# A change to a kernel

A Trainium2 kernel in raw Bass for eight cores. Each change is traced through the code before it is run; then its result is given, and at the end why.

## The inputs

From the reference program:

~~~python
kernel_name = 'mk_conv_preact_d2_conv_nchw2048_r2_bb03f7'
~~~

The reference program's inputs, by name, type and shape, before any split over the cores:

~~~text
x: float32 [4, 1024, 32, 32]
L0_conv_w_hw: float32 [32, 32, 1, 1]
L0_conv_b_hw: float32 [32]
L0_conv_gn_w: float32 [32]
L0_conv_gn_b: float32 [32]
L0_conv_w_b1: float32 [32, 32, 3, 3]
L0_conv_b_b1: float32 [32]
L0_conv_a_b1: float32 [1]
L0_conv_w_b2: float32 [32, 32, 3, 3]
L0_conv_b_b2: float32 [32]
L0_conv_a_b2: float32 [1]
L0_conv_w_cat: float32 [32, 64, 1, 1]
L0_conv_b_cat: float32 [32]
L1_conv_w_hw: float32 [32, 32, 1, 1]
L1_conv_b_hw: float32 [32]
L1_conv_gn_w: float32 [32]
L1_conv_gn_b: float32 [32]
L1_conv_w_b1: float32 [32, 32, 3, 3]
L1_conv_b_b1: float32 [32]
L1_conv_a_b1: float32 [1]
L1_conv_w_b2: float32 [32, 32, 3, 3]
L1_conv_b_b2: float32 [32]
L1_conv_a_b2: float32 [1]
L1_conv_w_cat: float32 [32, 64, 1, 1]
L1_conv_b_cat: float32 [32]
~~~

## The kernel

This version passes the check below. Parts that the changes do not touch are left out, as marked.

~~~python
from contextlib import ExitStack
import numpy as np
import concourse.bass as bass
from concourse import mybir
from concourse.alu_op_type import AluOpType as ALU
ACT = mybir.ActivationFunctionType
F32 = mybir.dt.float32
F16 = mybir.dt.float16
BF16 = mybir.dt.bfloat16
I32 = mybir.dt.int32
AX = mybir.AxisListType
CORES = 8
P = 128
B, CH, H, W = 4, 1024, 32, 32
CG = 32
G = P // CG
NPIX = H * W
TILES = B * CH // P // CORES
EPS = 1e-5
LAYERS = 2
LAST = LAYERS * TILES - 1
GX = 256
SHIFTS = (-1, 0, 1, 3)
PITCH = W + 2
LEAD = 2
SLOTS = H + 1
PADDED = LEAD + SLOTS * PITCH + 2
CONV_BASE = (0, -1)
CONV_DX = ((-1, 0, 1), (-2, 0, 2))
CONV_BLOCKS = ((0, 1, 2, None), (0, None, 1, 2))
HALF = NPIX // 2
HROWS = H // 2
VEC = ("b_hw", "gn_w", "gn_b", "b_b1", "b_b2", "b_cat", "a_b1", "a_b2")
NV = len(VEC)
C_CONV = NV
N_SMALL = C_CONV + 2 * 3 * CG
C_CATN = 0
C_CATT = 2 * P
N_CAT = 4 * P
REPS = 3
HLS = 3
class Inst:
    def __init__(self, n):
        self.n = n
    def __add__(self, d):
        return Inst(self.n + d)
    def __sub__(self, d):
        return Inst(self.n - d)
    @property
    def live(self):
        return 0 <= self.n <= LAST
    @property
    def layer(self):
        return self.n // TILES
    @property
    def parity(self):
        return self.n % 2
    @property
    def tile(self):
        return self.n % TILES
    @property
    def before(self):
        return Inst(self.n - TILES)
    @property
    def after(self):
        return Inst(self.n + TILES)
    def done(self, per=1):
        return (self.n + 1) * per
    @property
    def whole(self):
        return [(self.n + 1, slice(0, NPIX))]
    @property
    def parts(self):
        if self.n < LAST:
            return self.whole
        return [(self.n + 1 + i, slice(i * HALF, (i + 1) * HALF)) for i in range(2)]
def half(stage, i):
    def on_half(n):
        stage(n, n.parts[i:i + 1])
    return on_half
def run_steps(prologue, order, epilogue):
    ahead = set()
    for stage, n in prologue:
        stage(Inst(n))
        ahead.add((stage, n))
    for n in range(LAST):
        for stage, offset in order:
            if Inst(n + offset).live and (stage, n + offset) not in ahead:
                stage(Inst(n + offset))
    for stage, offset in epilogue:
        stage(Inst(LAST + offset))
def build(nc, x_in, par_in, hw_in, cat_in, out):
    with ExitStack() as ctx:
        def sb(name, shape, dt=F32):
            return ctx.enter_context(nc.sbuf_tensor(name, shape, dt))
        def psum(name, shape):
            return ctx.enter_context(nc.psum_tensor(name, shape, F32))
        sems = {}
        def sem(name):
            if name not in sems:
                sems[name] = ctx.enter_context(nc.semaphore(name))
            return sems[name]
# ... lines 103 to 108 left out
        single = {name: sb(name, [P, LAYERS])
                  for name in ("negbmax", "e11", "e11sum", "x11", "k0", "half_b_hw", "gn_w_n", "gn_w_v", "v12",
                               "least_v", "size_v", "small_v", "v_base", "vs_base", "vs_base_r", "whole_v",
                               "per_share", "half_tanh")}
        def col(name, la, k=None):
            return single[name][:, la:la + 1] if k is None else pair[name][:, la, k:k + 1]
        wscaled = sb("wscaled", [P, LAYERS, 2, 3 * CG])
# ... lines 116 to 122 left out
        nums = sb("nums", [P, 5])
# ... lines 124 to 153 left out
        SM = {}
        def sm(name, n, width=1):
            if name not in SM:
                SM[name] = (sum(w for _, w in SM.values()), width)
            at, w = SM[name]
            assert at + w <= 48
            return small[:, n.n % 4, at:at + w]
# ... lines 161 to 165 left out
        hps = psum("hps", [P, 512])
        LARGEST, LARGEST_CAT, SHARES = slice(0, 2 * LAYERS), slice(4, 4 + LAYERS), slice(8, 8 + 2 * LAYERS)
        HW_OUT = slice(0, 2 * H)
        MEAN, VAR, LOGIT, KAPPA = slice(0, 1), slice(4, 5), slice(8, 9), slice(12, 13)
        MOMENTS = slice(VAR.start, VAR.start + 2)
        def weights_bank(n):
            return zps[0] if n.n == LAST else wps
        def sum_of(n):
            return pre[0] if n.n == LAST else wsum
        def share_bank(n):
            return sps if n.n == LAST else hps
        def img(ap):
            return ap.rearrange("p (h w) -> p h w", w=W)
        def need(eng, name, n, per=1):
            if n.live:
                eng.wait_ge(sem(name), n.done(per))
        def sum_x(n):
            return sm("mom", n, 2)[:, 0:1]
        def sum_sq(n):
            return sm("mom", n, 2)[:, 1:2]
        def need_sums(eng, n):
            if n.layer == 0:
                need(eng, "sx", n)
            else:
                need(eng, "xnew", n.before)
        COPIES = [(g, s) for s in range(len(SHIFTS)) for g in range(G)]
        FIRST_BLOCKS = G * (len(SHIFTS) - 1)
        def need_first_blocks(eng, n):
            eng.wait_ge(sem(f"rep{n.n % REPS}"), 16 * (n.n // REPS + 1) * FIRST_BLOCKS)
        def need_last_block(eng, n):
            eng.wait_ge(sem(f"rep_last{n.n % REPS}"), 16 * (n.n // REPS + 1) * G)
        def x_of(n):
            return xin[n.tile] if n.layer == 0 else xmid[n.tile]
        FIRST_HALVES = [(f"load0_{i}", slice(i * HALF, (i + 1) * HALF)) for i in range(2)]
        def need_x(eng, n):
            if n.layer == 0:
                for name in (s for s, _ in FIRST_HALVES) if n.n == 0 else (f"load{n.tile}",):
                    eng.wait_ge(sem(name), 16)
            else:
                need(eng, "xnew", n.before)
        def replicate(eng, n):
            need(eng, "l", n)
            need(eng, "z2", n - REPS)
            eng.wait_ge(sem("pads"), HLS + 2 * REPS)
            src, dst = hl[n.n % HLS], rep[n.n % REPS]
            for g, s in COPIES:
                shift = SHIFTS[s]
                r0 = max(0, shift - 1)
                r1 = min(H, H + shift)
                at = LEAD + (r0 - shift + 1) * PITCH
                size = (r1 - r0) * PITCH
                eng.dma_start(
                    dst[s * CG:(s + 1) * CG, g, :, at:at + size],
                    src[g * CG:(g + 1) * CG, :, r0 * PITCH:r0 * PITCH + size],
                ).then_inc(sem(f"rep_last{n.n % REPS}" if s == len(SHIFTS) - 1 else f"rep{n.n % REPS}"), 16)
        block = ctx.enter_context(nc.Block())
        @block.sync
        def _(sp):
            for half_sem, at in FIRST_HALVES:
                sp.dma_start(xin[0][:, at], x_in[0][:, at]).then_inc(sem(half_sem), 16)
            sp.dma_start(par[:], par_in).then_inc(sem("par"), 16)
            def load(n):
                sp.dma_start(xin[n.tile][:], x_in[n.tile]).then_inc(sem(f"load{n.tile}"), 16)
            def load_hw(n):
                sp.dma_start(w_hw[:], hw_in).then_inc(sem("w_hw"), 16)
            def load_cat(n):
                sp.dma_start(w_cat[:], cat_in).then_inc(sem("w_cat"), 16)
            def replicate_all(n):
                replicate(sp, n)
            def store(n):
                if n.layer == 1:
                    for i, (count, at) in enumerate(n.parts):
                        if n.n == LAST - 1:
                            sp.wait_ge(sem("fin_pool"), 1)
                        else:
                            sp.wait_ge(sem("fin"), count - TILES - (n.n == LAST))
                        sp.dma_start(out[n.tile][:, at], yout[n.tile][:, at]).then_inc(sem(f"store{n.tile}_{i}"), 16)
            run_steps([(load, 1), (load_hw, 0), (load, 2), (load_cat, 0), (load, 3), (replicate_all, 0), (replicate_all, 1)],
                      [(replicate_all, 2), (store, -2)],
                      [(store, -2), (store, -1), (store, 0)])
            for n in range(TILES, LAST + 1):
                for i, _ in enumerate(Inst(n).parts):
                    sp.wait_ge(sem(f"store{n % TILES}_{i}"), 16)
        @block.gpsimd
        def _(pool):
            g = nc.gpsimd
            chain = [0]
            def then(ins):
                chain[0] += 1
                ins.then_inc(sem("setup_pool"), 1)
                pool.wait_ge(sem("setup_pool"), chain[0])
            then(g.memset(ones_blk[:], 0.0))
            for i in range(G):
                at = slice(i * CG, (i + 1) * CG)
                g.memset(ones_blk[at, at], 1.0).then_inc(sem("blocks"), 1)
            pool.wait_ge(sem("blocks"), G)
            g.memset(ones_all[:], 1.0).then_inc(sem("ones_all"), 1)
            g.memset(nums[:, 0:1], -0.5)
            g.memset(nums[:, 1:2], 0.5)
            g.memset(nums[:, 2:3], -1.0 / NPIX)
            g.memset(nums[:, 3:4], (4 * GX) ** 2 * EPS * NPIX)
            then(g.memset(nums[:, 4:5], 0.5 / GX))
            for i in range(HLS):
                rows = hl[i][:].rearrange("p e (h w) -> p (e h) w", w=PITCH)
                g.memset(rows[:, :, W:PITCH], 0.0).then_inc(sem("pads"), 1)
            head = LEAD + (1 - min(SHIFTS)) * PITCH
            tail = LEAD + (SLOTS + 1 - max(SHIFTS) - 1) * PITCH
            for i in range(REPS):
                g.memset(rep[i][:, :, :, 0:head], 0.0).then_inc(sem("pads"), 1)
                g.memset(rep[i][:, :, :, tail:PADDED], 0.0).then_inc(sem("pads"), 1)
            def deviation(n):
                need(pool, "veps", n)
                g.tensor_tensor(sm("rs", n, 2), sm("veps", n, 2), nums[:, 0:2], ALU.pow).then_inc(sem("rs"), 1)
                need(pool, "rs", n)
                g.tensor_tensor(sm("nmr", n), sm("negm", n), sm("rs", n, 2)[:, 0:1], ALU.mult).then_inc(sem("nmr"), 1)
            def normalise(n):
                need(pool, "xnew", n - 4)
                need(pool, "wsum", n - 3)
                g.tensor_scalar(gx[n.n % 4][:], x_of(n)[:], sm("negm", n), sm("rs", n, 2)[:, 0:1],
                                ALU.add, ALU.mult).then_inc(sem("gx"), 1)
            def half_scale(n):
                g.tensor_tensor(sm("hr", n), sm("rs", n, 2)[:, 0:1], nums[:, 4:5], ALU.mult).then_inc(sem("hr"), 1)
            def low(n):
                need(pool, "gx", n)
                need(pool, "h", n)
                dst = hl[n.n % HLS][:, :, :].rearrange("p e (h w) -> p e h w", w=PITCH)
                g.tensor_tensor(dst[:, 1, :, 0:W], img(gx[n.n % 4][:]), dst[:, 0, :, 0:W],
                                ALU.subtract).then_inc(sem("l"), 1)
            def scale_blocks(n):
                pool.wait_ge(sem("bases"), 1)
                for la in range(LAYERS):
                    g.tensor_scalar(v12_blk[:, la], ones_blk[:], col("v12", la), 0.0, ALU.mult, ALU.add).then_inc(sem("v12_blk"), 1)
                    g.tensor_scalar(v12_hi[:, la], ones_blk[:], col("v12", la), 0.0, ALU.mult, ALU.add).then_inc(sem("v12_blk"), 1)
            def scale_bases(n):
                for la in range(LAYERS):
                    g.tensor_scalar(v_blk[:, la], ones_blk[:], col("v_base", la), 0.0, ALU.mult, ALU.add).then_inc(sem("v_blk"), 1)
            def gate_columns(n):
                need(pool, "thw", n)
                g.tensor_scalar(colp1[n.n % 4][:], thw[n.n % 4][:, H:2 * H], 1.0, 1.0, ALU.add,
                                ALU.mult).then_inc(sem("colp1"), 1)
                need(pool, "colp1", n)
                need(pool, "gate", n - 2)
                need(pool, "gx", n)
                need(pool, "pre_c", n - 2)
                cols = colp1[n.n % 4][:].unsqueeze(1).broadcast_to([P, H, W])
                g.tensor_tensor(img(gate1[n.parity][:]), img(gx[n.n % 4][:]), cols, ALU.mult).then_inc(sem("gate1"), 1)
            def gate_mean(n):
                need(pool, "gate", n)
                g.tensor_tensor(sm("negmu", n), sm("gsum", n), nums[:, 2:3], ALU.mult).then_inc(sem("negmu"), 1)
            def gate_rstd(n):
                need(pool, "sqg", n)
                g.tensor_tensor(sm("vg", n), sm("gsq", n), nums[:, 3:4], ALU.add).then_inc(sem("vg"), 1)
                need(pool, "vg", n)
                g.tensor_tensor(sm("rg", n), sm("vg", n), nums[:, 0:1], ALU.pow).then_inc(sem("rg"), 1)
                need(pool, "rg", n)
                if n.n == 0:
# ... lines 322 to 328 left out
            def totals(n):
                g.tensor_scalar(sm("cx", n), sm("negm", n), float(NPIX), sum_x(n),
                                ALU.mult, ALU.add).then_inc(sem("cx"), 1)
                need(pool, "cx", n)
                g.tensor_tensor(sm("gsumx", n), sm("cx", n), sm("rs", n, 2)[:, 0:1], ALU.mult).then_inc(sem("gsumx"), 1)
                if n.layer == 0:
                    g.tensor_scalar(keep[:, n.tile:n.tile + 1], sm("negm", n), -2.0 * GX, 0.0,
# ... lines 336 to 344 left out
                if n.n == 0:
                    pool.wait_ge(sem("weights"), 1)
                scales = pair["scale"][:, n.layer]
                g.tensor_tensor(sm("gs", n, 2), scales, sm("gsumx", n).broadcast_to([P, 2]), ALU.mult).then_inc(sem("gs"), 1)
            def final(n):
                pool.wait_ge(sem("mty"), n.tile + 1)
                need(pool, "xnew", n)
                y = yout[n.tile]
                g.tensor_scalar(y[:], y[:], 0.5 / GX, mt[:, n.tile:n.tile + 1], ALU.mult, ALU.add).then_inc(sem("fin_pool"), 1)
            run_steps([(deviation, 0), (normalise, 0), (half_scale, 0), (deviation, 1), (normalise, 1), (low, 1),
                       (half_scale, 1), (deviation, 2), (half_scale, 2), (normalise, 2), (low, 2), (gate_columns, 0),
# ... lines 356 to 360 left out
        def _(act):
# ... lines 362 to 364 left out
            for blk, value in ((mean_blk, group_mean), (var_blk, group_mean / GX ** 2), (half_blk, 0.5)):
                a.activation(blk[:], ones_blk[:], ACT.Identity, scale=value).then_inc(sem("scaled_blocks"), 1)
            def softmax_gn_b(n):
                act.wait_ge(sem("negbmax"), 1)
                for la in range(LAYERS):
                    a.activation(col("e11", la), vec["gn_b"][la], ACT.Exp, bias=col("negbmax", la)).then_inc(sem("e11"), 1)
                    a.activation(gnb_e[:, la], gnb_all[:, la], ACT.Exp, bias=col("negbmax", la),
                                 accum_out=col("e11sum", la)).then_inc(sem("e11"), 1)
            def scale_cat(n):
                act.wait_ge(sem("w_cat"), 16)
                act.wait_ge(sem("weights"), 1)
                for la in range(LAYERS):
                    for k in range(2):
                        at = C_CATT + k * P
                        a.activation(cat_t[:, la, k], w_cat[:, la, at:at + P], ACT.Identity,
                                     scale=col("unscale", la, k)).then_inc(sem("cat_t"), 1)
            def square_x(n):
                need_x(act, n)
                need(act, "sqx", n - 1)
# ... lines 384 to 391 left out
                a.activation(junk[0][:], x_of(n)[:], ACT.Square, bias=sm("negm", n),
                             accum_out=sum_sq(n)).then_inc(sem("sqx"), 1)
            def high(n):
                need(act, "nmr", n)
                if (n - HLS).live:
                    need_first_blocks(act, n - HLS)
                    need_last_block(act, n - HLS)
                need(act, "wgx", n - HLS)
                dst = hl[n.n % HLS][:, :, :].rearrange("p e (h w) -> p e h w", w=PITCH)
                a.activation(dst[:, 0, :, 0:W], img(x_of(n)[:]), ACT.Identity, bias=sm("nmr", n),
                             scale=sm("rs", n, 2)[:, 0:1]).then_inc(sem("h"), 1)
            def gate_input(n):
                need(act, "negm", n)
                need(act, "rows", n)
                need(act, "xs", n)
                need(act, "hw", n - 4)
                a.activation(hwin[n.n % 4][:], xs[n.n % 4][:], ACT.Identity, bias=sm("negm", n),
                             scale=1.0 / W).then_inc(sem("hwin"), 1)
            def gates(n):
                need(act, "hw", n)
                need(act, "hr", n)
                if n.n == 0:
                    act.wait_ge(sem("scaled_vec"), 1)
                a.activation(thw[n.n % 4][:], sps[:, HW_OUT], ACT.Tanh, bias=col("half_b_hw", n.layer),
                             scale=sm("hr", n)).then_inc(sem("thw"), 1)
            def square_gate(n):
                need(act, "negmu", n)
                need(act, "sqg", n - 1)
                a.activation(junk[1][:], gate[n.parity][:], ACT.Square, bias=sm("negmu", n),
                             accum_out=sm("gsq", n)).then_inc(sem("sqg"), 1)
            def slope_conv(n, k, parts):
                need(act, f"pre{k + 1}", n - 1)
                la = n.layer
                for count, at in parts:
                    act.wait_ge(sem(f"z{k + 1}"), count)
                    a.activation(slope[k][:, at], zps[k][:, at], ACT.Identity, bias=col("slope_b", la, k),
                                 scale=vec[f"a_b{k + 1}"][la]).then_inc(sem(f"slope{k + 1}"), 1)
            def slope1(n):
                slope_conv(n, 0, n.whole)
            def slope2(n, parts=None):
                slope_conv(n, 1, parts or n.parts)
            def exponent(n):
                need(act, "negmax", n)
                a.activation(sm("e", n), lrep[n.n % 4][:, 0:1], ACT.Exp, bias=sm("negmax", n)).then_inc(sem("exp"), 1)
                a.activation(eall[n.n % 4][:], lall[n.n % 4][:], ACT.Exp, bias=sm("negmax", n),
                             accum_out=sm("esum", n)).then_inc(sem("esum"), 1)
            def constant_terms(n):
                need(act, "rsum", n)
                a.activation(sm("x21", n), sm("e", n), ACT.Identity, scale=sm("rsum", n)).then_inc(sem("x21"), 1)
                need(act, "shift", n)
                need(act, "x21", n)
                a.activation(sm("c", n), sm("x21", n), ACT.Identity, bias=col("k0", n.layer),
                             scale=sm("shift", n)).then_inc(sem("c"), 1)
            def kappa(n):
                need(act, "kappa", n)
                a.activation(sm("kap", n), share_bank(n)[:, KAPPA], ACT.Identity).then_inc(sem("kap"), 1)
            def tanh_weights(n, parts=None):
                need(act, "kap", n)
                for count, at in parts or n.parts:
                    act.wait_ge(sem("w"), count)
                    w = weights_bank(n)[:, at]
                    a.activation(w, w, ACT.Tanh, bias=sm("kap", n),
                                 scale=col("half_tanh", n.layer)).then_inc(sem("tanhw"), 1)
            def final(n, parts=None):
                if n.layer == 1:
                    act.wait_ge(sem("mty"), n.tile + 1)
                    y = yout[n.tile]
                    for count, at in parts or n.parts:
                        act.wait_ge(sem("xnew"), count)
                        a.activation(y[:, at], y[:, at], ACT.Identity, bias=mt[:, n.tile:n.tile + 1], scale=0.5 / GX).then_inc(sem("fin"), 1)
            run_steps([(square_x, 0), (high, 0), (square_x, 1), (high, 1), (square_x, 2), (gate_input, 0), (gates, 0),
                       (softmax_gn_b, 0), (high, 2), (scale_cat, 0), (gate_input, 1), (gates, 1), (gate_input, 2),
                       (square_x, 3), (slope1, 0), (slope2, 0), (square_gate, 0)],
                      [(slope2, -1), (gates, 1), (square_gate, 0), (square_x, 2), (exponent, -1),
                       (slope1, 0), (constant_terms, -1), (final, -2), (high, 2), (kappa, -1), (tanh_weights, -1),
                       (gate_input, 2)],
                      [(slope2, -1), (square_gate, 0), (exponent, -1), (slope1, 0), (constant_terms, -1), (final, -2),
                       (half(slope2, 0), 0), (half(slope2, 1), 0), (exponent, 0), (constant_terms, 0),
                       (kappa, -1), (tanh_weights, -1), (kappa, 0), (half(tanh_weights, 0), 0),
                       (half(tanh_weights, 1), 0), (half(final, 0), 0), (half(final, 1), 0)])
        @block.vector
        def _(dve):
            v = nc.vector
            chain = [0]
            def then(ins):
                chain[0] += 1
                ins.then_inc(sem("setup_dve"), 1)
                dve.wait_ge(sem("setup_dve"), chain[0])
# ... lines 480 to 482 left out
            def vec_of(name):
                return par[:, :, VEC.index(name)]
            def largest_conv(la):
                def stage(n):
                    dve.wait_ge(sem("par"), 16)
                    for k in range(2):
                        at = C_CONV + k * 3 * CG
                        v.tensor_reduce(wmax[:, 2 * la + k:2 * la + k + 1], par[:, la, at:at + 3 * CG], AX.X, ALU.max,
                                        apply_absolute_value=True).then_inc(sem("wmax"), 1)
                return stage
            def largest_cat(n):
                dve.wait_ge(sem("w_cat"), 16)
                for la in range(LAYERS):
                    v.tensor_reduce(wmax[:, 2 * LAYERS + la:2 * LAYERS + la + 1], w_cat[:, la, C_CATN:C_CATN + 2 * P], AX.X,
                                    ALU.max, apply_absolute_value=True).then_inc(sem("wmax_cat"), 1)
            def setup_vectors(n):
                then(v.tensor_copy(gnb_rep[:], vec_of("gn_b").unsqueeze(2).broadcast_to([P, LAYERS, CG])))
                for la in range(LAYERS):
                    ins = v.transpose(gnb_all[:, la], gnb_rep[:, la])
                then(ins)
                v.tensor_reduce(single["negbmax"][:], gnb_all[:], AX.X, ALU.max, negate=True).then_inc(sem("negbmax"), 1)
                v.tensor_scalar(single["half_b_hw"][:], vec_of("b_hw"), 0.5, None, ALU.mult).then_inc(sem("scaled_vec"), 1)
                then(v.tensor_scalar(single["gn_w_n"][:], vec_of("gn_w"), float(NPIX) ** 0.5, None, ALU.mult))
            def power_of_two(bound, largest):
                then(v.tensor_scalar(bound, largest, 2.0 ** -20, None, ALU.max))
                then(v.tensor_scalar(bound.bitcast(I32), bound.bitcast(I32), 0x7F800000, None, ALU.bitwise_and))
            def setup_scales(n):
                dve.wait_ge(sem("largest"), 1)
                power_of_two(p2[:, 0:2 * LAYERS], wps[:, LARGEST])
                p2_conv = p2[:, 0:2 * LAYERS].rearrange("p (l k) -> p l k", k=2)
                v.tensor_scalar(unscale, p2_conv, 2.0 ** -14 / GX, None, ALU.mult)
                then(v.reciprocal(scale, p2_conv))
                then(v.tensor_scalar(scale, scale, 2.0 ** 14, None, ALU.mult))
                v.scalar_tensor_tensor(bias, b_conv, float(GX), scale, ALU.mult, ALU.mult)
            def setup_weights(n):
                for la in range(LAYERS):
                    for k in range(2):
                        at = C_CONV + k * 3 * CG
                        ins = v.tensor_scalar(wscaled[:, la, k, :], par[:, la, at:at + 3 * CG], col("scale", la, k), None,
                                              ALU.mult)
                then(ins)
                v.tensor_tensor(slope_b, bias, alpha, ALU.mult)
                whole = wscaled[:].rearrange("p l k x -> p (l k x)")
                hi, lo = (w[:].rearrange("p l k d o -> p (l k d o)") for w in (whi, wlo))
                then(v.tensor_copy(hi, whole))
                v.tensor_tensor(lo, whole, hi, ALU.subtract).then_inc(sem("weights"), 1)
            def setup_shares(n):
                dve.wait_ge(sem("e11"), 2 * LAYERS)
                then(v.reciprocal(single["x11"][:], single["e11sum"][:]))
                v.tensor_tensor(single["x11"][:], single["x11"][:], single["e11"][:], ALU.mult).then_inc(sem("x11"), 1)
                dve.wait_ge(sem("x11"), 1)
                v.tensor_tensor(single["k0"][:], single["x11"][:], vec_of("b_cat"), ALU.mult)
            def setup_bases(n):
                p2_cat = p2[:, 2 * LAYERS:3 * LAYERS]
                least, size, small_v, base, vs_base, vs_base_r, whole_v, per_share = (
# ... lines 538 to 556 left out
                v.tensor_tensor(ratio[:, :, 1], vs[:, :, 1], vs_base_r, ALU.mult)
                v.scalar_tensor_tensor(base, vs_base, float(GX), per_share, ALU.mult, ALU.mult).then_inc(sem("bases"), 1)
            def setup_low_blocks(n):
                dve.wait_ge(sem("bases"), 1)
                dve.wait_ge(sem("v12_blk"), 2 * LAYERS)
                v.tensor_tensor(v12_lo[:], v12_blk[:], v12_hi[:], ALU.subtract).then_inc(sem("consts"), 1)
            def row_sums(n):
                if n.n == 0:
                    for i, (name, at) in enumerate(FIRST_HALVES):
                        dve.wait_ge(sem(name), 16)
                        ins = v.tensor_reduce(xs[0][:, i * HROWS:(i + 1) * HROWS], img(xin[0][:, at]), AX.X, ALU.add)
                else:
                    need_x(dve, n)
                    ins = v.tensor_reduce(xs[n.n % 4][:, 0:H], img(x_of(n)[:]), AX.X, ALU.add)
                ins.then_inc(sem("rows"), 1)
                if n.layer == 0:
                    need(dve, "rows", n)
                    v.tensor_reduce(sum_x(n), xs[n.n % 4][:, 0:H], AX.X, ALU.add).then_inc(sem("sx"), 1)
            def column_sums(n):
                v.tensor_reduce(xs[n.n % 4][:, H:2 * H], x_of(n)[:].rearrange("p (h w) -> p w h", w=W), AX.X,
                                ALU.add).then_inc(sem("xs"), 1)
            def pivot(n):
                need_sums(dve, n)
                first = x_of(n)[:, 0:1]
                v.tensor_scalar(sm("twice", n), first, 2.0, None, ALU.mult).then_inc(sem("twice"), 1)
                v.tensor_scalar(sm("around", n), first, -float(NPIX), sum_x(n), ALU.mult,
                                ALU.add).then_inc(sem("around"), 1)
            def mean(n):
                need(dve, "m", n)
                v.tensor_scalar(sm("negm", n), hps[:, MEAN], -1.0, None, ALU.mult).then_inc(sem("negm"), 1)
            def moments(n):
                mean(n)
                need(dve, "twice", n)
                v.tensor_scalar(sm("v2", n), hps[:, MEAN], -2.0, sm("twice", n), ALU.mult,
                                ALU.add).then_inc(sem("v2"), 1)
                need(dve, "v2", n)
                need(dve, "around", n)
                v.tensor_scalar(sm("moved", n), sm("v2", n), NPIX / 4.0, sm("around", n), ALU.mult,
                                ALU.add).then_inc(sem("moved"), 1)
                need(dve, "moved", n)
                need(dve, "sqx", n)
                v.tensor_scalar(sum_sq(n), sm("moved", n), sm("v2", n), sm("xsq", n), ALU.mult,
                                ALU.add).then_inc(sem("ssq"), 1)
            def variance(n):
                need(dve, "var", n)
                if n.layer == 0:
                    v.tensor_scalar(sm("veps", n, 2), hps[:, VAR].broadcast_to([P, 2]), EPS / GX ** 2, None,
                                    ALU.add).then_inc(sem("veps"), 1)
                    return
                mean_scaled, square_scaled = (hps[:, MOMENTS.start + i:MOMENTS.start + i + 1] for i in range(2))
                need(dve, "gs", n - 4)
                need(dve, "q", n - 4)
                v.tensor_scalar(sm("negm", n), mean_scaled, -float(GX ** 2), None, ALU.mult).then_inc(sem("negm"), 1)
                need(dve, "negm", n)
                v.scalar_tensor_tensor(sm("var", n), sm("negm", n), mean_scaled, square_scaled, ALU.mult,
                                       ALU.add).then_inc(sem("var_x"), 1)
                dve.wait_ge(sem("var_x"), n.tile + 1)
                v.tensor_scalar(sm("veps", n, 2), sm("var", n).broadcast_to([P, 2]), 0.0, 4 * EPS, ALU.max,
                                ALU.add).then_inc(sem("veps"), 1)
            def low(n):
                need(dve, "gx", n)
                need(dve, "h", n)
                dst = hl[n.n % HLS][:, :, :].rearrange("p e (h w) -> p e h w", w=PITCH)
                v.tensor_tensor(dst[:, 1, :, 0:W], img(gx[n.n % 4][:]), dst[:, 0, :, 0:W],
                                ALU.subtract).then_inc(sem("l"), 1)
            def prelu(n, k, parts):
                need(dve, "wsum" if k == 1 else "pre_c", n - 1)
                sums = sm("psum", n, 3)
                for count, at in parts:
                    i = k + count - n.done()
                    dve.wait_ge(sem(f"slope{k + 1}"), count)
                    v.scalar_tensor_tensor(pre[k][:, at], zps[k][:, at], col("bias", n.layer, k), slope[k][:, at],
                                           ALU.add, ALU.max, accum_out=sums[:, i:i + 1]).then_inc(sem(f"pre{k + 1}"), 1)
            def prelu1(n):
                prelu(n, 0, n.whole)
            def prelu2(n, parts=None):
                prelu(n, 1, parts or n.parts)
            def branch_sums(n):
                need(dve, "gs", n)
                need(dve, "pre1", n)
                need(dve, "pre2", n)
                v.tensor_tensor(sm("y", n, 2), sm("psum", n, 3)[:, 0:2], sm("gs", n, 2), ALU.add).then_inc(sem("y"), 1)
            def gate_rows(n):
                need(dve, "gate1", n)
                need(dve, "wsum", n - 2)
                need(dve, "sqg", n - 2)
                rows = thw[n.n % 4][:, 0:H].unsqueeze(2).broadcast_to([P, H, W])
                v.scalar_tensor_tensor(img(gate[n.parity][:]), rows, 1.0, img(gate1[n.parity][:]), ALU.add, ALU.mult,
                                       accum_out=sm("gsum", n)).then_inc(sem("gate"), 1)
            def logits(n):
                need(dve, "mx2", n)
                v.tensor_scalar(lrep[n.n % 4][:], share_bank(n)[:, LOGIT].broadcast_to([P, CG]), 1.0 / NPIX,
                                vec["b_cat"][n.layer], ALU.mult, ALU.add).then_inc(sem("logits"), 1)
                need(dve, "logits", n)
                v.transpose(lall[n.n % 4][:], lrep[n.n % 4][:]).then_inc(sem("lall"), 1)
                need(dve, "lall", n)
                v.tensor_reduce(sm("negmax", n), lall[n.n % 4][:], AX.X, ALU.max, negate=True).then_inc(sem("negmax"), 1)
            def softmax(n):
                need(dve, "esum", n)
                v.reciprocal(sm("rsum", n), sm("esum", n)).then_inc(sem("rsum"), 1)
                need(dve, "rsum", n)
                need(dve, "rwv", n)
                v.tensor_scalar(sm("u", n), sm("rsum", n), sm("rwv", n), sm("e", n), ALU.mult,
                                ALU.mult).then_inc(sem("u"), 1)
            def sum_second(n, parts=None):
                need(dve, "pre1", n)
                for count, at in parts or n.parts:
                    dve.wait_ge(sem("pre2"), count)
                    v.scalar_tensor_tensor(pre[1][:, at], pre[1][:, at], col("ratio", n.layer, 1), pre[0][:, at], ALU.mult,
                                           ALU.add).then_inc(sem("pre_c"), 1)
            def sum_gate(n, parts=None):
                need(dve, "u", n)
                need(dve, "gate", n)
                if n.n < LAST:
                    need(dve, "w", n - 1)
                for count, at in parts or n.parts:
                    dve.wait_ge(sem("pre_c"), count)
                    v.scalar_tensor_tensor(sum_of(n)[:, at], gate[n.parity][:, at], sm("u", n), pre[1][:, at], ALU.mult,
                                           ALU.add).then_inc(sem("wsum"), 1)
            def update(n, parts=None):
                need(dve, "q", n)
                if n.layer == 0:
                    need(dve, "tanhw", n)
                    v.scalar_tensor_tensor(xmid[n.tile][:], wps[:], sm("q", n), gx[n.n % 4][:], ALU.add, ALU.mult,
                                           accum_out=sum_x(n.after)).then_inc(sem("xnew"), 1)
                    return
                for count, at in parts or n.parts:
                    dve.wait_ge(sem("tanhw"), count)
                    v.scalar_tensor_tensor(yout[n.tile][:, at], weights_bank(n)[:, at], sm("q", n), gx[n.n % 4][:, at], ALU.add,
                                           ALU.mult).then_inc(sem("xnew"), 1)
            run_steps([(row_sums, 0), (pivot, 0), (moments, 0), (largest_conv(0), 0), (variance, 0), (largest_conv(1), 0),
                       (row_sums, 1), (pivot, 1), (low, 0), (moments, 1), (setup_scales, 0), (row_sums, 2), (variance, 1),
                       (setup_weights, 0), (mean, 2), (column_sums, 0), (setup_vectors, 0),
                       (variance, 2), (largest_cat, 0), (row_sums, 3), (setup_shares, 0), (column_sums, 1),
                       (column_sums, 2), (mean, 3), (gate_rows, 0), (prelu1, 0),
                       (setup_bases, 0), (variance, 3), (gate_rows, 1), (prelu2, 0), (setup_low_blocks, 0)],
                      [(prelu2, -1), (branch_sums, -1), (sum_second, -1), (logits, -1),
                       (row_sums, 2), (variance, 2), (softmax, -1), (sum_gate, -1), (prelu1, 0),
                       (column_sums, 2), (gate_rows, 1), (update, -1)],
                      [(prelu2, -1), (branch_sums, -1), (sum_second, -1), (logits, -1),
                       (softmax, -1), (sum_gate, -1), (prelu1, 0),
                       (half(prelu2, 0), 0), (branch_sums, 0), (half(prelu2, 1), 0), (half(sum_second, 0), 0),
                       (logits, 0), (half(sum_second, 1), 0), (softmax, 0), (half(sum_gate, 0), 0), (half(sum_gate, 1), 0),
                       (update, -1), (half(update, 0), 0), (half(update, 1), 0)])
        @block.tensor
        def _(pe):
            t = nc.tensor
            def warm_up(bank, times):
                def stage(n):
                    pe.wait_ge(sem("ones_all"), 1)
                    for _ in range(times):
                        t.matmul(bank[:, HALF:HALF + P], ones_all[:], ones_all[:], start=True, stop=True)
                return stage
            def setup_largest(n):
                pe.wait_ge(sem("ones_all"), 1)
                pe.wait_ge(sem("wmax"), 2 * LAYERS)
                t.matmul(wps[:, LARGEST], ones_all[:], wmax[:, 0:2 * LAYERS], start=True, stop=True).then_inc(sem("largest"), 1)
            def setup_shares(n):
                pe.wait_ge(sem("weights"), 1)
                pe.wait_ge(sem("wmax_cat"), LAYERS)
                t.matmul(wps[:, LARGEST_CAT], ones_all[:], wmax[:, 2 * LAYERS:3 * LAYERS], start=True, stop=True)
                pe.wait_ge(sem("x11"), 1)
                for la in range(LAYERS):
                    for k in range(2):
                        at, to = C_CATN + k * P, SHARES.start + 2 * la + k
                        ins = t.matmul(wps[:, to:to + 1], w_cat[:, la, at:at + P], col("x11", la), start=True, stop=True)
                ins.then_inc(sem("v12"), 1)
            def conv_part(n, k, half, d):
                la = n.layer
                if half == 0 and d == 0:
                    if k == 0:
                        need_first_blocks(pe, n)
                    if k == 1 or n.n > 1:
                        need_last_block(pe, n)
                    if n.n == 0:
                        pe.wait_ge(sem("weights"), 1)
                    need(pe, f"pre{k + 1}", n - 1)
                row0 = CONV_BASE[k] + 1 + half * HROWS
                at = LEAD + row0 * PITCH + CONV_DX[k][d]
                used = P - CG if n.n < 2 and k == 0 else P
                passes = ((0, whi), (0, wlo), (1, whi))
                for p, (part, w) in enumerate(passes):
                    for g in range(G):
                        view = rep[n.n % REPS][0:used, g, part, at:at + (HROWS - 1) * PITCH + W]
                        rows = bass.AP(view.tensor, view.offset, [view.ap[0], [PITCH, HROWS], [1, W]])
                        ins = t.matmul(zps[k][g * CG:(g + 1) * CG, half * HALF:(half + 1) * HALF],
                                       w[0:used, la, k, d, :], rows,
                                       start=(d == 0 and p == 0), stop=(d == 2 and p == 2))
                if d == 2 and (half == 1 or k == 1 and len(n.parts) == 2):
                    ins.then_inc(sem(f"z{k + 1}"), 1)
            PARTS = [(k, half, d) for k in range(2) for half in range(2) for d in range(3)]
            def conv(first, last):
                def stage(n):
                    for part in PARTS[first:last]:
                        conv_part(n, *part)
                return stage
            def mean_x2(n):
                need(pe, "y", n)
                if n.n == LAST:
# ... lines 756 to 768 left out
            def mean_x(n):
                need_sums(pe, n)
                if n.n == 0:
                    pe.wait_ge(sem("scaled_blocks"), 2)
                need(pe, "veps", n - 1)
                t.matmul(hps[:, MEAN], mean_blk[:], sum_x(n), start=True, stop=True).then_inc(sem("m"), 1)
            def var_x(n):
                need(pe, "ssq" if n.n < 2 else "sqx", n)
                if n.layer == 0:
                    need(pe, "negm", n)
                    t.matmul(hps[:, VAR], var_blk[:], sum_sq(n), start=True, stop=True).then_inc(sem("var"), 1)
                    return
                need_sums(pe, n)
                need(pe, "logits", n - 3)
                t.matmul(hps[:, MOMENTS], var_blk[:], sm("mom", n, 2), start=True, stop=True).then_inc(sem("var"), 1)
            def hw_gates(n):
                need(pe, "hwin", n)
                need(pe, "thw", n - 1)
                if n.n == 0:
                    pe.wait_ge(sem("w_hw"), 16)
                t.matmul(sps[:, HW_OUT], w_hw[:, n.layer], hwin[n.n % 4][:],
                         start=True, stop=True).then_inc(sem("hw"), 1)
            def constants(n):
                if n.n == 0:
                    pe.wait_ge(sem("scaled_blocks"), 3)
                need(pe, "c", n)
                need(pe, "logits", n)
                need(pe, "veps", n + 3 if (n + 3).live else Inst(LAST))
                t.matmul(share_bank(n)[:, KAPPA], half_blk[:], sm("c", n), start=True, stop=True).then_inc(sem("kappa"), 1)
            def weights_gx(n):
                if n.n == 0:
                    pe.wait_ge(sem("consts"), 1)
                need(pe, "pre1" if n.n == LAST else "xnew", n if n.n == LAST else n - 1)
                passes = ((0, v12_hi), (0, v12_lo), (1, v12_hi))
                for half in range(2):
                    at = slice(half * HALF, (half + 1) * HALF)
                    for p, (part, w) in enumerate(passes):
                        rows = hl[n.n % HLS][:, part].rearrange("p (h w) -> p h w", w=PITCH)
                        ins = t.matmul(weights_bank(n)[:, at], w[:, n.layer],
                                       rows[:, half * HROWS:(half + 1) * HROWS, 0:W], start=(p == 0), stop=False)
                ins.then_inc(sem("wgx"), 1)
            def weights(n, parts=None):
                if n.n == 0:
                    pe.wait_ge(sem("v_blk"), LAYERS)
                for count, part in parts or n.parts:
                    pe.wait_ge(sem("wsum"), count)
                    for at in (slice(0, HALF), slice(HALF, NPIX)) if part == slice(0, NPIX) else (part,):
                        ins = t.matmul(weights_bank(n)[:, at], v_blk[:, n.layer], sum_of(n)[:, at], start=False, stop=True)
                    ins.then_inc(sem("w"), 1)
            first, second, third, fourth, fifth = conv(0, 2), conv(2, 4), conv(4, 6), conv(6, 8), conv(8, 12)
            run_steps([(mean_x, 0), (var_x, 0), (setup_largest, 0), (mean_x, 1), (warm_up(zps[1], 8), 0), (var_x, 1),
                       (warm_up(zps[1], 5), 0), (mean_x, 2), (warm_up(zps[1], 12), 0), (var_x, 2),
                       (warm_up(zps[1], 3), 0), (hw_gates, 0), (warm_up(zps[1], 16), 0), (first, 0),
                       (second, 0), (mean_x, 3), (hw_gates, 1), (third, 0), (fourth, 0), (setup_shares, 0), (var_x, 3),
                       (fifth, 0),
                       (warm_up(wps, 4), 0)],
                      [(first, 0), (hw_gates, 1), (second, 0), (mean_x2, -1), (third, 0),
                       (var_x, 2), (weights_gx, -1), (fourth, 0), (constants, -1), (weights, -1),
                       (fifth, 0)],
                      [(conv(0, 6), 0), (mean_x2, -1), (conv(6, 12), 0), (weights_gx, -1), (mean_x2, 0),
                       (constants, -1), (weights, -1), (weights_gx, 0), (constants, 0),
                       (half(weights, 0), 0), (half(weights, 1), 0)])
def pack(w_hw, b_hw, gn_w, gn_b, w_b1, b_b1, a_b1, w_b2, b_b2, a_b2, w_cat, b_cat):
    small, hw, cat = (np.zeros((P, size), np.float32) for size in (N_SMALL, P, N_CAT))
    for i, a in enumerate((b_hw, gn_w, gn_b, b_b1, b_b2, b_cat)):
        small[:, i] = np.tile(a, G)
    small[:, 6], small[:, 7] = a_b1[0], a_b2[0]
    for k, w in enumerate((w_b1, w_b2)):
        taps = w.transpose(2, 1, 3, 0)
        for s, row in enumerate(CONV_BLOCKS[k]):
            if row is not None:
                at = C_CONV + k * 3 * CG
                small[s * CG:(s + 1) * CG, at:at + 3 * CG] = taps[row].reshape(CG, 3 * CG)
    for g in range(G):
        rows = slice(g * CG, (g + 1) * CG)
        def put(into, at, m):
            into[rows, at + g * CG:at + (g + 1) * CG] = m
        put(hw, 0, w_hw[:, :, 0, 0].T)
        for k in range(2):
# ... lines 848 to 851 left out
NAMES = ("w_hw", "b_hw", "gn_w", "gn_b", "w_b1", "b_b1", "a_b1", "w_b2", "b_b2", "a_b2", "w_cat", "b_cat")
def kernel(**inputs):
# ... lines 854 to 859 left out
    x_in = nc.dram_tensor("x_in", x.shape[1:], F32, kind="ExternalInput").ap()
    given = [nc.dram_tensor(name, a.shape, F32, kind="ExternalInput").ap() for name, a in params.items()]
    out = nc.dram_tensor("out", x.shape[1:], F32, kind="ExternalOutput").ap()
# ... lines 863 to 867 left out
~~~

## The check

Each version is built for the chip and then run in the instruction-level simulator with its race detector on. The run must end, and the outputs must be finite and agree with the reference within bounds. A version can fail by a data race, a semaphore race, a deadlock, NaN or inf, wrong values, a read of memory that it has not written, or a refusal by the build. The simulator fills memory that was never written with NaN and refuses most reads of bytes that still belong to an earlier tile.

## Change 1, to the kernel above

~~~diff
--- before.py
+++ after.py
@@ -189,6 +189,8 @@
             else:
                 need(eng, "xnew", n.before)
         COPIES = [(g, s) for s in range(len(SHIFTS)) for g in range(G)]
+        FIRST_ON_SP = [(0, 0), (1, 0), (0, 1), (1, 1), (2, 1), (3, 1), (2, 3), (3, 3)]
+        FIRST_ON_ACT = [(2, 2), (3, 2), (2, 0), (3, 0), (0, 2), (1, 2), (0, 3), (1, 3)]
         FIRST_BLOCKS = G * (len(SHIFTS) - 1)
         def need_first_blocks(eng, n):
             eng.wait_ge(sem(f"rep{n.n % REPS}"), 16 * (n.n // REPS + 1) * FIRST_BLOCKS)
@@ -203,12 +205,12 @@
                     eng.wait_ge(sem(name), 16)
             else:
                 need(eng, "xnew", n.before)
-        def replicate(eng, n):
+        def replicate(eng, n, copies=None):
             need(eng, "l", n)
             need(eng, "z2", n - REPS)
             eng.wait_ge(sem("pads"), HLS + 2 * REPS)
             src, dst = hl[n.n % HLS], rep[n.n % REPS]
-            for g, s in COPIES:
+            for g, s in copies or COPIES:
                 shift = SHIFTS[s]
                 r0 = max(0, shift - 1)
                 r1 = min(H, H + shift)
@@ -231,7 +233,7 @@
             def load_cat(n):
                 sp.dma_start(w_cat[:], cat_in).then_inc(sem("w_cat"), 16)
             def replicate_all(n):
-                replicate(sp, n)
+                replicate(sp, n, FIRST_ON_SP if n.n == 0 else COPIES)
             def store(n):
                 if n.layer == 1:
                     for i, (count, at) in enumerate(n.parts):
@@ -240,7 +242,7 @@
                         else:
                             sp.wait_ge(sem("fin"), count - TILES - (n.n == LAST))
                         sp.dma_start(out[n.tile][:, at], yout[n.tile][:, at]).then_inc(sem(f"store{n.tile}_{i}"), 16)
-            run_steps([(load, 1), (load_hw, 0), (load, 2), (load_cat, 0), (load, 3), (replicate_all, 0), (replicate_all, 1)],
+            run_steps([(load, 1), (load_hw, 0), (load, 2), (load_cat, 0), (replicate_all, 0), (load, 3), (replicate_all, 1)],
                       [(replicate_all, 2), (store, -2)],
                       [(store, -2), (store, -1), (store, 0)])
             for n in range(TILES, LAST + 1):
@@ -275,7 +277,7 @@
                 g.memset(rep[i][:, :, :, tail:PADDED], 0.0).then_inc(sem("pads"), 1)
             def deviation(n):
                 need(pool, "veps", n)
-                g.tensor_tensor(sm("rs", n, 2), sm("veps", n, 2), nums[:, 0:2], ALU.pow).then_inc(sem("rs"), 1)
+                g.tensor_tensor(sm("rs", n, 2), sm("veps", n).broadcast_to([P, 2]), nums[:, 0:2], ALU.pow).then_inc(sem("rs"), 1)
                 need(pool, "rs", n)
                 g.tensor_tensor(sm("nmr", n), sm("negm", n), sm("rs", n, 2)[:, 0:1], ALU.mult).then_inc(sem("nmr"), 1)
             def normalise(n):
@@ -426,6 +428,8 @@
                     act.wait_ge(sem(f"z{k + 1}"), count)
                     a.activation(slope[k][:, at], zps[k][:, at], ACT.Identity, bias=col("slope_b", la, k),
                                  scale=vec[f"a_b{k + 1}"][la]).then_inc(sem(f"slope{k + 1}"), 1)
+            def replicate_rest(n):
+                replicate(act, n, FIRST_ON_ACT)
             def slope1(n):
                 slope_conv(n, 0, n.whole)
             def slope2(n, parts=None):
@@ -459,10 +463,10 @@
                     for count, at in parts or n.parts:
                         act.wait_ge(sem("xnew"), count)
                         a.activation(y[:, at], y[:, at], ACT.Identity, bias=mt[:, n.tile:n.tile + 1], scale=0.5 / GX).then_inc(sem("fin"), 1)
-            run_steps([(square_x, 0), (high, 0), (square_x, 1), (high, 1), (square_x, 2), (gate_input, 0), (gates, 0),
+            run_steps([(square_x, 0), (high, 0), (square_x, 1), (replicate_rest, 0), (high, 1), (square_x, 2), (gate_input, 0), (gates, 0),
                        (softmax_gn_b, 0), (high, 2), (scale_cat, 0), (gate_input, 1), (gates, 1), (gate_input, 2),
-                       (square_x, 3), (slope1, 0), (slope2, 0), (square_gate, 0)],
-                      [(slope2, -1), (gates, 1), (square_gate, 0), (square_x, 2), (exponent, -1),
+                       (square_x, 3), (slope1, 0), (slope2, 0), (square_gate, 0), (gates, 2), (exponent, 0)],
+                      [(slope2, -1), (square_x, 2), (gates, 1), (square_gate, 0), (exponent, -1),
                        (slope1, 0), (constant_terms, -1), (final, -2), (high, 2), (kappa, -1), (tanh_weights, -1),
                        (gate_input, 2)],
                       [(slope2, -1), (square_gate, 0), (exponent, -1), (slope1, 0), (constant_terms, -1), (final, -2),
@@ -600,7 +604,7 @@
             def variance(n):
                 need(dve, "var", n)
                 if n.layer == 0:
-                    v.tensor_scalar(sm("veps", n, 2), hps[:, VAR].broadcast_to([P, 2]), EPS / GX ** 2, None,
+                    v.tensor_scalar(sm("veps", n), hps[:, VAR], EPS / GX ** 2, None,
                                     ALU.add).then_inc(sem("veps"), 1)
                     return
                 mean_scaled, square_scaled = (hps[:, MOMENTS.start + i:MOMENTS.start + i + 1] for i in range(2))
@@ -611,7 +615,7 @@
                 v.scalar_tensor_tensor(sm("var", n), sm("negm", n), mean_scaled, square_scaled, ALU.mult,
                                        ALU.add).then_inc(sem("var_x"), 1)
                 dve.wait_ge(sem("var_x"), n.tile + 1)
-                v.tensor_scalar(sm("veps", n, 2), sm("var", n).broadcast_to([P, 2]), 0.0, 4 * EPS, ALU.max,
+                v.tensor_scalar(sm("veps", n), sm("var", n), 0.0, 4 * EPS, ALU.max,
                                 ALU.add).then_inc(sem("veps"), 1)
             def low(n):
                 need(dve, "gx", n)
@@ -688,10 +692,10 @@
                        (row_sums, 1), (pivot, 1), (low, 0), (moments, 1), (setup_scales, 0), (row_sums, 2), (variance, 1),
                        (setup_weights, 0), (mean, 2), (column_sums, 0), (setup_vectors, 0),
                        (variance, 2), (largest_cat, 0), (row_sums, 3), (setup_shares, 0), (column_sums, 1),
-                       (column_sums, 2), (mean, 3), (gate_rows, 0), (prelu1, 0),
-                       (setup_bases, 0), (variance, 3), (gate_rows, 1), (prelu2, 0), (setup_low_blocks, 0)],
+                       (mean, 3), (prelu1, 0), (setup_bases, 0), (gate_rows, 0), (variance, 3), (column_sums, 2),
+                       (gate_rows, 1), (prelu2, 0), (setup_low_blocks, 0)],
                       [(prelu2, -1), (branch_sums, -1), (sum_second, -1), (logits, -1),
-                       (row_sums, 2), (variance, 2), (softmax, -1), (sum_gate, -1), (prelu1, 0),
+                       (variance, 2), (row_sums, 2), (softmax, -1), (sum_gate, -1), (prelu1, 0),
                        (column_sums, 2), (gate_rows, 1), (update, -1)],
                       [(prelu2, -1), (branch_sums, -1), (sum_second, -1), (logits, -1),
                        (softmax, -1), (sum_gate, -1), (prelu1, 0),
@@ -726,14 +730,14 @@
                 if half == 0 and d == 0:
                     if k == 0:
                         need_first_blocks(pe, n)
-                    if k == 1 or n.n > 1:
+                    if k == 1:
                         need_last_block(pe, n)
                     if n.n == 0:
                         pe.wait_ge(sem("weights"), 1)
                     need(pe, f"pre{k + 1}", n - 1)
                 row0 = CONV_BASE[k] + 1 + half * HROWS
                 at = LEAD + row0 * PITCH + CONV_DX[k][d]
-                used = P - CG if n.n < 2 and k == 0 else P
+                used = P - CG if k == 0 else P
                 passes = ((0, whi), (0, wlo), (1, whi))
                 for p, (part, w) in enumerate(passes):
                     for g in range(G):
@@ -822,8 +826,8 @@
                        (second, 0), (mean_x, 3), (hw_gates, 1), (third, 0), (fourth, 0), (setup_shares, 0), (var_x, 3),
                        (fifth, 0),
                        (warm_up(wps, 4), 0)],
-                      [(first, 0), (hw_gates, 1), (second, 0), (mean_x2, -1), (third, 0),
-                       (var_x, 2), (weights_gx, -1), (fourth, 0), (constants, -1), (weights, -1),
+                      [(first, 0), (hw_gates, 1), (second, 0), (mean_x2, -1), (var_x, 2), (third, 0),
+                       (weights_gx, -1), (fourth, 0), (constants, -1), (weights, -1),
                        (fifth, 0)],
                       [(conv(0, 6), 0), (mean_x2, -1), (conv(6, 12), 0), (weights_gx, -1), (mean_x2, 0),
                        (constants, -1), (weights, -1), (weights_gx, 0), (constants, 0),
~~~

### Trace

1. The diff in order.
   - FIRST_ON_SP and FIRST_ON_ACT: new lists of (g, s) for tile 0. `replicate` takes `copies`. It touches rep[0], hl[0], sems rep0 and rep_last0.
   - SP prologue: `(replicate_all, 0)` goes ahead of `(load, 3)`.
   - Pool `deviation`: reads `veps` one column wide, broadcast to two.
   - ACT: new stage `replicate_rest`, placed after `(square_x, 1)`. `(gates, 2), (exponent, 0)` are appended to the prologue. `square_x` precedes `gates` in the loop.
   - DVE `variance`: writes `veps` with width 1, in both layers.
   - DVE prologue: `(column_sums, 2)` goes from before `(mean, 3)` to after `(variance, 3)`. `(gate_rows, 0)` goes after `(setup_bases, 0)`. In the loop `variance` precedes `row_sums`.
   - PE: `need_last_block` only for k == 1, `used` is 96 for every k == 0, `var_x` goes before `third`.

2. Does the split cover all 16 copies? SP has s=0 for g 0,1, s=1 for g 0..3, s=3 for g 2,3. ACT has s=2 for g 0..3, s=0 for g 2,3, s=3 for g 0,1. rep0 receives 6+6 = 12 increments of 16, which is 192 = 16*1*FIRST_BLOCKS. rep_last0 receives 2+2, which is 64. Both waits ask for the full total, so the order of the two queues is immaterial. The Trainium skill's DMA page says only the full count means that the data landed, and these waits use it. Replication 3 follows `need(eng, "z2", n - REPS)` and needs l(3), hence h(3), and `high(3)` waits rep0 and rep_last0 first. No later increment can meet the earlier waits.

3. Can ACT stop in `replicate_rest(0)`? It waits l ≥ 1 and pads ≥ 9. DVE reaches `low(0)` after row_sums(0), pivot(0), moments(0), variance(0), row_sums(1) and pivot(1). Those, and largest_conv(0) and largest_conv(1) between them, need sqx(0), load1, par and the PE stages for tile 0. `low(0)` itself needs gx(0) and h(0), and `(high, 0)` is ahead on ACT. Pads come from Pool before its stages. Nothing there needs high(1). On SP, load(3) is first needed by row_sums(3) and square_x(3), after low(0). This one closes.

4. `veps` width: Pool's block is traced before DVE's, so `sm("veps", n)` registers width 1, and both variance forms now write one column. `sm("veps", n).broadcast_to([P, 2])` reads that column twice against nums[:, 0:2], so rs gets the powers -0.5 and 0.5 as before. The `gs` line uses the same kind of broadcast on this engine. No unwritten column is read by the printed lines.

5. Conv k == 0 with 96 rows: CONV_BLOCKS[0] is (0, 1, 2, None), and `pack` leaves row block 3 zero for k = 0. Partitions 0..95 of rep are blocks s 0..2, covered by `need_first_blocks`. For k == 1, part 6 waits for the last block. The values and order hold.

6. PE `var_x(n+2)` before `third(n)`. Middle trip n = 3: var_x(5) waits sqx(5), xnew(1) and logits(2). mean_x2(2) has just been issued ahead, so logits(2) can come. xnew(1) is DVE's update in trip 2, whose inputs are PE, ACT and Pool stages of trip 2 or earlier. Bank hps: ACT's read in kappa(1) precedes square_x(5) on ACT's strict FIFO, and DVE's read for logits(2) is waited for. DVE's variance(5) follows var(5). For n = 0 and 1 the stages are already in the prologue. No collision on the printed lines.

7. ACT loop: `square_x(n+2)` before `gates(n+1)`. At n = 2, square_x(4) waits xnew(0), which DVE gives at the end of trip 1. That update stands behind gate_rows(2), needing thw(2), and gates(2) is in ACT's prologue. The order itself admits no cycle there.

8. Now the DVE prologue. The new tail is `(column_sums, 1), (mean, 3), (prelu1, 0), (setup_bases, 0), (gate_rows, 0), (variance, 3), (column_sums, 2), (gate_rows, 1)`. Who needs the moved xs(2)? `gate_input` has `need(act, "xs", n)`, so gate_input(2) waits xs ≥ 3. The only increments of xs are in `column_sums`, so the third one comes from column_sums(2).
   ACT's prologue is `(gate_input, 1), (gates, 1), (gate_input, 2), (square_x, 3), (slope1, 0), (slope2, 0)`. slope1(0) therefore stands behind gate_input(2).
   What does DVE wait for ahead of column_sums(2)? prelu1(0) calls `prelu(n, 0, n.whole)`, with `dve.wait_ge(sem(f"slope{k + 1}"), count)`. Here count is 1, so slope1 ≥ 1. slope1 is incremented only in `slope_conv` with k = 0, which for tile 0 is `(slope1, 0)`.

9. The values at the stop: xs = 2 after column_sums(0) and column_sums(1), and slope1 = 0. ACT waits xs ≥ 3 in gate_input(2). DVE waits slope1 ≥ 1 in prelu1(0). Could another engine release either wait? No Pool, PE or SP line increments `xs` or `slope1`. Could ACT run past its wait? The waits sit in each engine's own instruction stream, and ScalarE and VectorE queues are strict FIFO by the Trainium skill's PSUM page, so neither later instruction can overtake. Before the change column_sums(2) stood ahead of prelu1(0), and the loop did not exist.

10. Is the stop met before anything else? ACT reaches gate_input(2) through gates(1), which needs hw(1) and hr(1). PE's hw_gates(1) follows first(0) and second(0), and needs hwin(1) and thw(0). Their inputs include those from column_sums(0), column_sums(1) and the copies of tile 0. None needs xs(2). Even if something stopped sooner, the run would still not end.

11. `(exponent, 0)` before square_gate(1): exponent(0) needs negmax(0), hence logits(0), y(0) and gs(0). Whether Pool puts gate_rstd(1) ahead of totals(0) is in omitted lines, so this stays open. It is not needed for the finding.

12. Weighing: the copies split, the veps width, the 96-row convolution and the hps ordering close on printed lines. The cycle of step 8 lies wholly in printed lines, depends on no timing, and is met in the prologue before any output is stored. The forecast is that ACT and DVE wait on each other for ever, in gate_input(2) and prelu1(0).

Verdict before the run: it deadlocks (chance of passing: 2 in 100).

### Result

The version deadlocked.

~~~text
DeadlockException: Deadlock detected!
simulate(): machine quiescent with 25 timeline(s) still parked — deadlock:
  core 0 I-108: parked on SemWait { wait: SyncWait { sync_type: semaphore, id: 107, ant_name: Some("l"), wait_mode: sem_ge_imm, wait_value: Some(4), wait_reg: None }, receive_overhead_ns: 0 }
  core 0 I-1543: parked on SemWait { wait: SyncWait { sync_type: semaphore, id: 158, ant_name: Some("sqx"), wait_mode: sem_ge_imm, wait_value: Some(4), wait_reg: None }, receive_overhead_ns: 12 }
  core 0 I-284: parked on SemWait { wait: SyncWait { sync_type: semaphore, id: 142, ant_name: Some("gate"), wait_mode: sem_ge_imm, wait_value: Some(1), wait_reg: None }, receive_overhead_ns: 35 }
  core 0 I-600: parked on SemWait { wait: SyncWait { sync_type: semaphore, id: 161, ant_name: Some("xs"), wait_mode: sem_ge_imm, wait_value: Some(3), wait_reg: None }, receive_overhead_ns: 8 }
[cut]
~~~

## Trying a fix

Step 8 of the trace names this cycle. The message's `xs` ≥ 3 is ACT in gate_input(2); PE's `sqx` ≥ 4 is var_x(3), behind square_x(3). Pool's `gate` ≥ 1 and SP's `l` ≥ 4 follow. DVE's line is cut. `(column_sums, 2)` must precede `(prelu1, 0)`.

~~~diff
--- before.py
+++ after.py
@@ -693,5 +693,5 @@
                        (setup_weights, 0), (mean, 2), (column_sums, 0), (setup_vectors, 0),
                        (variance, 2), (largest_cat, 0), (row_sums, 3), (setup_shares, 0), (column_sums, 1),
-                       (mean, 3), (prelu1, 0), (setup_bases, 0), (gate_rows, 0), (variance, 3), (column_sums, 2),
+                       (column_sums, 2), (mean, 3), (prelu1, 0), (setup_bases, 0), (gate_rows, 0), (variance, 3),
                        (gate_rows, 1), (prelu2, 0), (setup_low_blocks, 0)],
                       [(prelu2, -1), (branch_sums, -1), (sum_second, -1), (logits, -1),
~~~

`column_sums(2)` has no wait of its own and follows row_sums(2), which waited for the load, so `xs` reaches 3 and ACT goes on to slope1(0). Its old place before mean(3) is restored; the other moves stay. The main risk is the `(exponent, 0)` now ahead of square_gate(1): it needs gs(0) from Pool, whose order is left out. totals(0) likely precedes gate_rstd(1), so a pass is likely. Chance of passing: 85 in 100.

The patched version passed the check.

The run confirms that this order ends with correct outputs in the simulator; the patched version was not run on a chip. It cures the cycle, and gives up only the later place of `column_sums(2)`. The cause's "must precede" is too strong: moving `(gate_input, 2)` behind `(slope1, 0)` on ACT would break the same cycle. The forecast's order of totals(0) and gate_rstd(1) was a guess at left-out lines.

## Why change 1 failed

The rule is from the code: each engine meets its waits in program order, so a cycle of such waits stops the run whatever the timing. The skill's account of strict FIFO queues for ScalarE and VectorE agrees. Before the change `(column_sums, 2)` stood ahead of prelu1(0), so ACT could pass gate_input(2) with no help from `slope1`. A chip would hang too (not run), because these are real semaphore waits and no other printed line increments `xs` or `slope1`.

The trace in hindsight. Steps 8 and 9 decided it, and both hold. Recounts hold too: 6+6 copies give 192 on rep0, 2+2 give 64 on rep_last0, and pads reach 9. Step 11 left `(exponent, 0)` before square_gate(1) open because Pool's order of `gate_rstd` and `totals` is left out. The patched version keeps that order, so in the simulator it does not block. It also keeps the split copies, the narrow `veps`, the 96-row convolution, the early `var_x` of step 6, the early `square_x` of step 7 and the DVE loop's `variance` ahead of `row_sums`. They passed together; no run tested one of them alone.

To carry over. When a stage moves later in one engine's hand-written order, list every wait it now stands behind, and check that the stage giving each of those is not queued on another engine behind a wait for the moved stage's own semaphore, directly or through a chain of waits on further engines.
